# A change to a kernel

A Trainium2 kernel in Tile. Each change is traced through the code before it is run; then its result is given, and at the end why.

## The inputs

From the reference program:

~~~python
kernel_name = 'mk_prb_d2_jaxref_r4_28a8d3'
~~~

The reference program's inputs, by name, type and shape:

~~~text
L0_attn_hidden_states: float32 [4, 512, 512]
L0_attn_position_ids: int32 [4, 512]
L0_attn_q_w: float32 [512, 512]
L0_attn_k_w: float32 [512, 512]
L0_attn_v_w: float32 [512, 512]
L0_attn_o_w: float32 [512, 512]
L0_attn_W1: float32 [32, 16, 16]
L0_attn_b1: float32 [32, 1, 16]
L0_attn_ttt_norm_weight: float32 [32, 16]
L0_attn_ttt_norm_bias: float32 [32, 16]
L0_attn_ttt_lr_weight: float32 [32, 1, 512]
L0_attn_ttt_lr_bias: float32 [32, 1]
L0_attn_learnable_token_idx: float32 [16]
L0_attn_post_norm_weight: float32 [512]
L0_attn_post_norm_bias: float32 [512]
L0_ffn_gate_w: float32 [1408, 512]
L0_ffn_up_w: float32 [1408, 512]
L0_ffn_down_w: float32 [512, 1408]
L0_ffn_gate_s: float32 [1408]
L0_ffn_up_s: float32 [1408]
L0_ffn_down_s: float32 [512]
L1_attn_W_DKV: float32 [512, 128]
L1_attn_b_DKV: float32 [128]
L1_attn_W_UK: float32 [128, 2048]
L1_attn_b_UK: float32 [2048]
L1_attn_W_UV: float32 [128, 2048]
L1_attn_b_UV: float32 [2048]
L1_attn_W_DQ: float32 [512, 384]
L1_attn_b_DQ: float32 [384]
L1_attn_W_UQ: float32 [384, 2048]
L1_attn_b_UQ: float32 [2048]
L1_attn_W_QR: float32 [128, 64]
L1_attn_W_KR: float32 [128, 64]
L1_attn_W_O: float32 [2048, 512]
L1_attn_b_O: float32 [512]
L1_ffn_gate_up_proj: float32 [4, 512, 1024]
L1_ffn_down_proj: float32 [4, 512, 512]
~~~

## The kernel

This version passes the check below. Parts that the changes do not touch are left out, as marked.

~~~python
# ... lines 1 to 5 stand in the diff
from concourse import mybir
from concourse.masks import make_identity
from concourse._compat import with_exitstack
F32 = mybir.dt.float32
AF = mybir.ActivationFunctionType
ALU = mybir.AluOpType
AX = mybir.AxisListType
PSUM = bass.MemoryType.PSUM
P = 128
B, L, HS = 4, 512, 512
NT = B * L
NC = HS // P
NH, HD, K = 32, 16, 16
NM = L // K
NG = 16
W2 = NG * HD
CH = 4
CT = CH * K
NCHUNK = NM // CH
# ... lines 25 to 30 stand in the diff
NI = INTER // P
H, D, KVC, QC, RD = 16, 128, 128, 384, 64
HALF = RD // 2
THETA = 10000.0
NHG = 4
HPG = H // NHG
KQ = P - HALF
E, EI = 4, 512
@with_exitstack
def trunk_kernel(ctx: ExitStack, tc: tile.TileContext, a: dict, out: bass.AP):
    nc = tc.nc
    const = ctx.enter_context(tc.tile_pool(name="const", bufs=1))
    def load(pool, name, shape, src=None, eng=None):
# ... lines 44 to 82 stand in the diff
        ps_pj = px.enter_context(tc.tile_pool(name="b_pspj", bufs=2, space=PSUM))
        ps_ff = px.enter_context(tc.tile_pool(name="b_psff", bufs=2, space=PSUM))
        ps_dn = px.enter_context(tc.tile_pool(name="b_psdn", bufs=1, space=PSUM))
        ps_st = px.enter_context(tc.tile_pool(name="b_psst", bufs=1, space=PSUM))
        quarters = [slice(32 * q, 32 * q + 32) for q in range(4)]
        def mm(out, lhsT, rhs, start=True, stop=True):
# ... lines 89 to 230 stand in the diff
            tcols = slice(u * P, (u + 1) * P)
            def split(ap):
                return ap.rearrange("p (be al h d) -> p be al h d", be=NC, al=4, h=2)
            pk = psum()
            for be in range(NC):
                nc.tensor.transpose(pk[:, be * P : (be + 1) * P], k1[ch][:, be, tcols], ident)
            for h in range(2):
# ... lines 238 to 243 stand in the diff
            for h in range(2):
                nc.vector.tensor_add(
                    view[:, :, h, 64:128].rearrange("p be (al d) -> p be al d", d=HD),
# ... lines 247 to 252 stand in the diff
                    pl,
                    xTs[ch][:, c, tcols],
                    lrw[:, c, :].rearrange("p (al r) -> p r al", r=32)[:, :NS, :],
                    c == 0,
                    c == NC - 1,
                )
            nc.vector.tensor_add(t[:, :, 128:RW], pl, lrb_s)
            nc.scalar.activation(t[:, :, 128:RW], t[:, :, 128:RW], AF.Sigmoid)
            for b2 in range(2):
                for i in range(CH):
                    p0 = b2 * CT + i * K
# ... lines 264 to 269 stand in the diff
            ch, i = divmod(n, CH)
            kv = wk.tile([P, B, RW], F32, tag="kv", name=f"kv_{n}", bufs=3)
            nc.sync.dma_start(out=kv, in_=rows_d[ch][i].rearrange("s t b x -> (s t) b x"))
            def at(t, r):
                return t[r].rearrange("p be (b t) -> p b be t", b=B)[:, :, :, i * K : (i + 1) * K]
            sk = wk.tile([P, B, NC, 2, K], F32, tag="sk", name=f"sk_{n}")
            for h in range(2):
                nc.gpsimd.tensor_scalar_mul(sk[:, :, :, h, :], at(k1[ch], slice(0, P)), m2[:, h : h + 1])
            for al, r in enumerate(quarters):
                nc.gpsimd.tensor_copy(
                    wq_bd[r, :, al, HD:].rearrange("p (b be) t -> p b be t", b=B), at(q1[ch], r)
                )
            km = wk.tile([P, B, 4, 2, HD], F32, tag="km", name=f"km_{n}")
            for h in range(2):
                nc.gpsimd.tensor_scalar_mul(
# ... lines 285 to 289 left out
        def weights_out(n):
# ... lines 291 to 293 left out
            wh = wk.tile([P, NG, 2, HD], F32, tag="wh", name=f"wh_{n}")
# ... lines 295 to 297 left out
        def first_product(n, pre):
            pz = ps_st.tile([P, NG, 2 * HD], F32, tag="pz", name=f"pz_{n}")
# ... lines 300 to 310 left out
        def gradient(n, pz, pre):
# ... lines 312 to 327 left out
            def by_batch(ap):
                return ap.rearrange("p (b al) d -> p b (al d)", b=B)
# ... lines 330 to 343 left out
            nc.vector.scalar_tensor_tensor(u, xh, -1.0 / HD, u, ALU.mult, ALU.add)
            g = wk.tile([P, NG, HD], F32, tag="grad", name=f"grad_{n}")
            nc.vector.tensor_mul(g, u, spread(rl.rearrange("p b al -> p (b al)")))
            return g
        def update(n, g, pre):
            for be, r in enumerate(quarters):
                (nc.vector.tensor_copy if be < 2 else nc.scalar.copy)(g_bd[r, :, be, :], g[r])
            for b in range(B):
                for al, r in enumerate(quarters):
                    mm(
                        wacc[r, b].rearrange("p be d -> p (be d)"),
                        pre["km"][:, 4 * b + al, :],
                        g_bd[:, 4 * b + al].rearrange("p be d -> p (be d)"),
                        False,
                        True,
# ... lines 359 to 367 stand in the diff
            for be, r in enumerate(quarters):
                nc.vector.scalar_tensor_tensor(
                    a_bd[r, :, be, :K],
                    pz[r, :, HD:],
                    1.0,
                    mneg[r].unsqueeze(1).to_broadcast([32, NG, K]),
# ... lines 374 to 384 stand in the diff
                        a_bd[:, 4 * b + al],
                        False,
# ... lines 387 to 393 stand in the diff
            if i == CH - 1:
# ... lines 395 to 403 stand in the diff
                hid[ch] = wk.tile([P, NI, CW], F32, tag="hid", name=f"hid_{ch}", bufs=1)
            pf = ps_ff.tile([P, 2, CW], F32, tag="pf", name=f"pf_{ch}_{i}")
            for j, nm in enumerate(("wg", "wu")):
                w = wk.tile([P, NC, P], F32, tag=nm, name=f"{nm}_{ch}_{i}")
                nc.sync.dma_start(out=w, in_=a[nm][i])
                for c in range(NC):
                    mm(pf[:, j, :], w[:, c, :], xTs[ch][:, c, :], c == 0, c == NC - 1)
            sg = wk.tile([P, CW], F32, tag="sg", name=f"sg_{ch}_{i}")
            nc.scalar.activation(sg, pf[:, 0, :], AF.Silu, scale=gs[:, i : i + 1])
# ... lines 413 to 452 stand in the diff
                half = zb[:, 2 * j : 2 * j + 2].rearrange("p c t -> p (c t)")
                pv = psum()
                mm(pv, ones16, sq[:, 2 * j : 2 * j + 2].rearrange("p c t -> p (c t)"))
                rs = wk.tile([P, 512], F32, tag="pn_rs", name=f"pn_rs_{ch}_{j}", bufs=1)
                nc.scalar.activation(rs, pv, AF.Sqrt, bias=eps_ttt, scale=1.0)
                nc.vector.reciprocal(rs, rs)
                nc.vector.tensor_mul(half, half, rs)
            for be in range(NC):
                nc.scalar.activation(
# ... lines 462 to 472 stand in the diff
                for be in range(NC):
                    mm(pt[:, u : u + 1], sq[:, be, u * P : (u + 1) * P], onesd[:, :1], be == 0, be == NC - 1)
            nc.scalar.activation(rt, pt[:, :2], AF.Sqrt, bias=eps_ttt, scale=1.0)
            nc.vector.reciprocal(rt, rt)
            for u in range(2):
                po = psum()
                for be in range(NC):
                    mm(po, zb[:, be, u * P : (u + 1) * P], wo[:, be, :], be == 0, be == NC - 1)
                t = yf.pop((ch, u))
                nc.vector.scalar_tensor_tensor(t, po, rt[:, u : u + 1], t, ALU.mult, ALU.add)
                for b2 in range(2):
# ... lines 484 to 591 stand in the diff
                    nc.tensor.matmul(
                        po,
                        lhsT=inter[:, i, b * P : (b + 1) * P],
                        rhs=dn[:, i, :],
                        start=(i == 0),
                        stop=(i == EI // P - 1),
                    )
                nc.vector.tensor_add(y[b][:, e, :], po, y[b][:, e, :])
                nc.gpsimd.tensor_add(y[b][:, e, :], y[b][:, e, :], bo)
    with ExitStack() as px:
        one = px.enter_context(tc.tile_pool(name="e_one", bufs=1))
        wk = px.enter_context(tc.tile_pool(name="e_wk", bufs=2))
        ps_pj = px.enter_context(tc.tile_pool(name="e_pspj", bufs=3, space=PSUM))
        ps_sc = px.enter_context(tc.tile_pool(name="e_pssc", bufs=3, space=PSUM))
        ps_tr = px.enter_context(tc.tile_pool(name="e_pstr", bufs=2, space=PSUM))
        scale = 1.0 / math.sqrt(D)
# ... lines 608 to 613 left out
        def head_bias(name, wr):
            bias = load(one, name, [P, H])
            pb = ps_pj.tile([P, L], F32, tag="pj", name=f"pb_{name}")
# ... lines 617 to 623 left out
        for b in range(B):
            pt = ps_tr.tile([P, E, P], F32, tag="tr", name=f"lv_tr_{b}")
# ... lines 626 to 628 left out
        def turned(w, nm):
            pt = ps_tr.tile([P, HPG, P], F32, tag="tr", name=f"ptw_{nm}")
# ... lines 631 to 635 left out
        def group_weights(hg):
# ... lines 637 to 650 left out
            ow = wk.tile([P, HPG, HS], F32, tag="ow", name=f"ow_{hg}", bufs=1)
# ... lines 652 to 673 left out
        def queries_keys(hg, b, h, w):
            nm = f"{hg}_{b}_{h}"
# ... lines 676 to 691 left out
        def softmax(qT, kT, nm):
            pr = wk.tile([P, E, L], F32, tag="pr", name=f"prob_{nm}")
            for i in range(E):
                ps = ps_sc.tile([P, L], F32, tag="sc", name=f"sc_{nm}_{i}")
# ... lines 696 to 703 left out
        def context(pr, b, ctxT, h, nm):
            prT = wk.tile([P, E, L], F32, tag="prT", name=f"prT_{nm}")
            for i in range(E):
                pt = ps_tr.tile([P, E, P], F32, tag="tr", name=f"tr_{nm}_{i}")
# ... lines 708 to 716 left out
        def project_out(hg, b, w, ctxT):
            for e in range(E):
                po = ps_pj.tile([P, HS], F32, tag="pj", name=f"po_{hg}_{b}_{e}")
# ... lines 720 to 731 left out
        ws, cs, qk, probs = {}, {}, {}, {}
        ws[0] = group_weights(0)
        for i in range(len(units) + 2):
            if i < len(units):
                hg, b, h = units[i]
# ... lines 737 to 761 left out
        "tinv": np.tile((np.float32(1.0) / (i + 1).astype(np.float32))[None], (P, 1)),
# ... lines 763 to 767 left out
    hg, bp, h2 = np.meshgrid(np.arange(4), np.arange(2), np.arange(2), indexing="ij")
    head = hg.reshape(-1)[None, :] * 8 + q[:, None] * 2 + h2.reshape(-1)[None, :]
    w1 = inp["L0_attn_W1"][head, r16[:, None]].reshape(P, W2)
    b1 = inp["L0_attn_b1"][head, 0].reshape(P, W2)
    gamma = inp["L0_attn_ttt_norm_weight"][head].reshape(P, W2)
    beta = inp["L0_attn_ttt_norm_bias"][head].reshape(P, W2)
# ... lines 774 to 776 left out
    cols = (np.arange(H)[:, None] * D + perm[None, :]).reshape(-1)
# ... lines 778 to 834 left out
~~~

## The check

Each version is built for the chip and then run in the instruction-level simulator with its race detector on. The run must end, and the outputs must be finite and agree with the reference within bounds. A version can fail by a data race, a semaphore race, a deadlock, NaN or inf, wrong values, a read of memory that it has not written, or a refusal by the build. The simulator fills memory that was never written with NaN and refuses most reads of bytes that still belong to an earlier tile. Tile gives a tile its slot at its first write; tiles of one tag take their slots in the order in which the code first writes them, while other ready work may be reordered; a deadlock over slots is found when the kernel is built. The race detector takes semaphore waits and drains, with what follows from them, as order. Queue order serves between TensorE's matmuls and transposes, except in the row-tile case below; on another engine it does not order a compute instruction's write after an earlier compute instruction's read, whatever the distance. It also counts as data races, when nothing orders them, two engines on one PSUM bank and 32-partition quadrant, reads included; two matmuls from different row tiles of one tiling mode into one bank and quadrant; and two Pool instructions in which different Q7 cores both read or both write the same 16 partitions, the cores being counted from each operand's start partition. A wait on an engine's compute instruction covers its earlier compute instructions. Most reads of SBUF or PSUM bytes last written under another tensor's name are refused, padding included.

## Change 1, to the kernel above

~~~diff
--- before.py
+++ after.py
@@ -1,5 +1,6 @@
 import math
 from contextlib import ExitStack
+from itertools import chain
 import numpy as np
 import concourse.bass as bass
 import concourse.tile as tile
@@ -25,6 +26,8 @@
 CW = B * CT
 NS = 8
 RW = 2 * 64 + 4
+START = 17.0
+STEP_A, STEP_B, STEP_C = 11.0, 4.0, 8.0
 TTT_EPS = 1e-6
 LN_EPS = 1e-5
 INTER = 1408
@@ -44,39 +47,18 @@
         t = pool.tile(shape, F32, tag=name, name=name)
         (eng or nc.sync).dma_start(out=t, in_=a[name] if src is None else src)
         return t
-    def bcast_row(pool, name, n, src=None):
-        t = pool.tile([P, n], F32, tag=name, name=name)
-        row = a[name] if src is None else src
-        nc.gpsimd.dma_start(out=t, in_=row.unsqueeze(0).to_broadcast([P, n]))
-        return t
     ident = const.tile([P, P], F32, tag="ident", name="ident")
     make_identity(nc, ident)
     eps_ln = const.tile([P, 1], F32, tag="eps_ln", name="eps_ln")
     nc.vector.memset(eps_ln, LN_EPS)
     dram = ctx.enter_context(tc.tile_pool(name="dram", bufs=1, space=bass.MemoryType.DRAM))
     yd = dram.tile([B, L, HS], F32, tag="yd", name="yd")
+    xe_d = dram.tile([2 * NCHUNK, P, NC, E, 32], F32, tag="xe_d", name="xe_d")
+    bo = const.tile([P, HS], F32, tag="bo", name="bo")
     eps_ttt = const.tile([P, 1], F32, tag="eps_ttt", name="eps_ttt")
     nc.vector.memset(eps_ttt, TTT_EPS)
     def rows_of(ap, b):
         return ap[b].rearrange("(j e) d -> j e d", e=E)
-    def layernorm_T(src, wk, psp, b, put):
-        st = wk.tile([P, E, 6], F32, tag="ln_st", name=f"ln_st{b}")
-        mv = wk.tile([P, E, 2], F32, tag="ln_mv", name=f"ln_mv{b}")
-        for e in range(E):
-            nc.vector.bn_stats(out=st[:, e, :], in_=src[:, e, :])
-            nc.vector.bn_aggr(out=mv[:, e, :], in_=st[:, e, :])
-        rs = wk.tile([P, E], F32, tag="ln_rs", name=f"ln_rs{b}")
-        nc.scalar.activation(rs, mv[:, :, 1], AF.Sqrt, bias=eps_ln, scale=1.0)
-        nc.vector.reciprocal(rs, rs)
-        for e in range(E):
-            xn = wk.tile([P, HS], F32, tag="ln_xn", name=f"ln_xn{b}_{e}")
-            nc.vector.tensor_scalar(
-                xn, src[:, e, :], mv[:, e, 0:1], rs[:, e : e + 1], ALU.subtract, ALU.mult
-            )
-            pt = psp.tile([P, NC, P], F32, tag="ln_pt", name=f"ln_pt{b}_{e}")
-            for c in range(NC):
-                nc.tensor.transpose(pt[:, c, :], xn[:, c * P : (c + 1) * P], ident)
-            put(e, pt)
     with ExitStack() as px:
         one = px.enter_context(tc.tile_pool(name="b_one", bufs=1))
         wk = px.enter_context(tc.tile_pool(name="b_wk", bufs=2))
@@ -89,142 +71,108 @@
             nc.tensor.matmul(out, lhsT=lhsT, rhs=rhs, start=start, stop=stop, skip_group_check=True)
         def psum():
             return ps_pj.tile([P, 512], F32, tag="pj", name="pj")
-        def norm(ch):
-            xT = wk.tile([P, NC, CW], F32, tag="xT", name=f"xT{ch}", bufs=3)
-            for u in range(2):
-                xt = wk.tile([P, HS], F32, tag="xt", name=f"xt{ch}_{u}")
-                load_rows(xt, a["x"], ch, u)
-                st = wk.tile([P, 6], F32, tag="ln_st", name=f"ln_st{ch}_{u}")
-                mv = wk.tile([P, 2], F32, tag="ln_mv", name=f"ln_mv{ch}_{u}")
-                nc.vector.bn_stats(out=st, in_=xt)
-                nc.vector.bn_aggr(out=mv, in_=st)
-                rs = wk.tile([P, 1], F32, tag="ln_rs", name=f"ln_rs{ch}_{u}")
-                nc.scalar.activation(rs, mv[:, 1:2], AF.Sqrt, bias=eps_ln, scale=1.0)
-                nc.vector.reciprocal(rs, rs)
-                nc.vector.tensor_scalar(xt, xt, mv[:, 0:1], rs, ALU.subtract, ALU.mult)
-                pt = psum().rearrange("p (c t) -> p c t", c=NC)
-                for c in range(NC):
-                    nc.tensor.transpose(pt[:, c, :], xt[:, c * P : (c + 1) * P], ident)
-                nc.scalar.copy(xT[:, :, u * P : (u + 1) * P], pt)
-            return xT
+        xTs, xns = {}, {}
         def load_rows(t, src, ch, u):
             for b2 in range(2):
                 nc.sync.dma_start(
                     out=t[b2 * CT : (b2 + 1) * CT, :], in_=src[2 * u + b2, ch * CT : (ch + 1) * CT, :]
                 )
-        xTs = {0: norm(0)}
+        def row_norm(dst, src, nm):
+            st = wk.tile([P, 6], F32, tag="ln_st", name=f"ln_st{nm}")
+            mv = wk.tile([P, 2], F32, tag="ln_mv", name=f"ln_mv{nm}")
+            nc.vector.bn_stats(out=st, in_=src)
+            nc.vector.bn_aggr(out=mv, in_=st)
+            rs = wk.tile([P, 1], F32, tag="ln_rs", name=f"ln_rs{nm}")
+            nc.scalar.activation(rs, mv[:, 1:2], AF.Sqrt, bias=eps_ln, scale=1.0)
+            nc.vector.reciprocal(rs, rs)
+            nc.vector.tensor_scalar(dst, src, mv[:, 0:1], rs, ALU.subtract, ALU.mult)
+        def transposed(src):
+            pt = psum().rearrange("p (c t) -> p c t", c=NC)
+            for c in range(NC):
+                nc.tensor.transpose(pt[:, c, :], src[:, c * P : (c + 1) * P], ident)
+            return pt
+        def norm_rows(ch):
+            for u in range(2):
+                xt = wk.tile([P, HS], F32, tag="xt", name=f"xt{ch}_{u}", bufs=4)
+                load_rows(xt, a["x"], ch, u)
+                row_norm(xt, xt, f"{ch}_{u}")
+                xns[ch, u] = xt
+        def norm_turn(ch):
+            xTs[ch] = wk.tile([P, NC, CW], F32, tag="xT", name=f"xT{ch}", bufs=3)
+            for u in range(2):
+                nc.scalar.copy(xTs[ch][:, :, u * P : (u + 1) * P], transposed(xns.pop((ch, u))))
+                yield 0.6
+        norm_rows(0)
         wk_w = load(one, "wk", [P, NC, HS], a["wk"].rearrange("(c p) o -> p c o", p=P))
-        wv_w = load(one, "wv", [P, NC, HS], a["wv"].rearrange("(c p) o -> p c o", p=P), nc.scalar)
-        wq_w = load(one, "wq", [P, NC, HS], a["wq"].rearrange("(c p) o -> p c o", p=P))
-        lrw = load(one, "lrw", [P, NC, P], a["lrw"].rearrange("(c p) m -> p c m", p=P), nc.scalar)
-        lrb = bcast_row(one, "lrb", P, a["lrb"].rearrange("p o -> (p o)"))
-        m2 = load(one, "m2", [P, 2])
-        bones = load(one, "bones", [P, P])
-        cmask = load(one, "cmask", [P, 2, K])
-        tinv = load(one, "tinv", [P, K])
-        tok = bcast_row(one, "tok", K)
+        wv_w = load(one, "wv", [P, NC, HS], a["wv"].rearrange("(c p) o -> p c o", p=P))
         def by_head(name):
             return a[name].rearrange("(al r) (be bp h d) -> al r be bp h d", al=4, be=4, bp=2, h=2)[:, 0, :, 0]
-        def channel_row(name):
-            t = one.tile([P, NC, 4, 32], F32, tag=f"{name}_row", name=f"{name}_row")
-            for be in range(NC):
-                row = by_head(name)[:, be].rearrange("al h d -> al (h d)")
-                nc.gpsimd.dma_start(out=t[:, be], in_=row.unsqueeze(0).to_broadcast([P, 4, 32]))
-            return t.rearrange("p be al x -> p (be al x)")
-        def token_rows(name):
-            t = one.tile([P, 4, HD], F32, tag=f"{name}_tok", name=f"{name}_tok")
-            for be in range(NC):
-                for h in range(2):
-                    s = be * 2 + h
-                    nc.sync.dma_start(
-                        out=t[16 * s : 16 * s + 16], in_=by_head(name)[:, be, h].unsqueeze(0).to_broadcast([16, 4, HD])
-                    )
-            return t
-        def by_channel(name):
-            t = one.tile([P, NC], F32, tag=f"{name}_ch", name=f"{name}_ch")
-            for al in range(4):
-                nc.sync.dma_start(out=t[quarters[al], :], in_=by_head(name)[al].rearrange("be h d -> (h d) be"))
-            return t
-        gamma_row = channel_row("gamma")
-        gbeta_row = channel_row("beta")
-        g2 = token_rows("gamma")
-        b0 = token_rows("b1")
+        row = {nm: wk.tile([P, HS], F32, tag="yf", name=f"row_{nm}", bufs=4)[:1] for nm in ("gamma", "beta", "dsc", "small")}
+        rows_small = row["small"][:, : P + K]
+        for name in ("gamma", "beta"):
+            nc.scalar.dma_start(
+                out=row[name].rearrange("o (be al x) -> o be al x", be=NC, al=4),
+                in_=by_head(name).rearrange("al be h d -> be al (h d)").unsqueeze(0),
+            )
+        nc.scalar.dma_start(out=rows_small[:, :P], in_=a["lrb"].rearrange("p o -> o p"))
+        nc.scalar.dma_start(out=rows_small[:, P:], in_=a["tok"].unsqueeze(0))
+        bones = load(one, "bones", [P, P], eng=nc.scalar)
+        m2 = load(one, "m2", [P, 2], eng=nc.scalar)
+        gamma_row = wk.tile([P, HS], F32, tag="xr", name="gamma_row")
+        gbeta_row = one.tile([P, HS], F32, tag="gbeta_row", name="gbeta_row")
+        lrw = load(one, "lrw", [P, NC, P], a["lrw"].rearrange("(c p) m -> p c m", p=P))
+        wq_w = load(one, "wq", [P, NC, HS], a["wq"].rearrange("(c p) o -> p c o", p=P))
+        one_row = one.tile([1, P], F32, tag="one_row", name="one_row")
+        nc.vector.memset(one_row, 1.0)
+        def spread_row(dst, src):
+            pr = psum()[:, : src.shape[-1]]
+            mm(pr, one_row, src)
+            nc.vector.tensor_copy(dst, pr)
+        spread_row(gamma_row, row["gamma"])
+        spread_row(gbeta_row, row["beta"])
+        lrb = one.tile([P, P + K], F32, tag="lrb", name="lrb")
+        spread_row(lrb, rows_small)
+        tok = lrb[:, P:]
+        sel8 = one.tile([NS, P], F32, tag="sel8", name="sel8")
+        tok8 = one.tile([NS, 2, 4, HD], F32, tag="tok8", name="tok8")
+        for h in range(2):
+            r = slice(4 * h, 4 * h + 4)
+            nc.gpsimd.dma_start(
+                out=sel8[r], in_=a["bones"].rearrange("(be h r) p -> h be r p", be=4, h=2)[h, :, 0]
+            )
+            for j, name in enumerate(("gamma", "b1")):
+                nc.gpsimd.dma_start(out=tok8[r, j], in_=by_head(name)[:, :, h].rearrange("al be d -> be al d"))
         w0 = one.tile([P, NC, HD], F32, tag="w0", name="w0")
         for al in range(4):
             for h in range(2):
                 src = a["W1"].rearrange("p (be bp h d) -> p be bp h d", be=4, bp=2, h=2)
                 p0 = 32 * al + 16 * h
-                nc.scalar.dma_start(out=w0[p0 : p0 + 16], in_=src[32 * al : 32 * al + 16, :, 0, h, :])
+                nc.gpsimd.dma_start(out=w0[p0 : p0 + 16], in_=src[32 * al : 32 * al + 16, :, 0, h, :])
+        cmask = load(one, "cmask", [P, 2, K], eng=nc.gpsimd)
+        tinv = load(one, "tinv", [P, K], eng=nc.gpsimd)
+        by_tok = one.tile([P, 2, 4, HD], F32, tag="by_tok", name="by_tok")
         nc.vector.tensor_mul(gbeta_row, gbeta_row, gamma_row)
         nc.vector.tensor_sub(wv_w, wk_w, wv_w)
         nc.vector.tensor_mul(wv_w, wv_w, gamma_row.unsqueeze(1).to_broadcast([P, NC, HS]))
         lrb_s = one.tile([P, NS, 4], F32, tag="lrb_s", name="lrb_s")
-        nc.vector.tensor_copy(lrb_s, lrb.rearrange("p (al r) -> p r al", r=32)[:, :NS, :])
-        nc.vector.tensor_add(tok, tok, tinv)
-        nc.vector.tensor_scalar(tok, tok, 0.0, 1.0 / HD, ALU.max, ALU.mult)
-        ntok = one.tile([P, 1], F32, tag="ntok", name="ntok")
-        nc.vector.tensor_scalar_mul(ntok, tok[:, K - 1 : K], -1.0)
-        m2n = one.tile([P, 2], F32, tag="m2n", name="m2n")
-        nc.vector.tensor_scalar_mul(m2n, m2, ntok)
-        mneg = one.tile([P, K], F32, tag="mneg", name="mneg")
-        nc.vector.tensor_add(mneg, cmask[:, 0, :], cmask[:, 1, :])
-        nc.vector.tensor_mul(mneg, mneg, tok)
-        nc.vector.tensor_mul(g2, g2, g2)
-        def centre(t):
-            s = one.tile([P, 4], F32, tag="cen", name="cen")
-            nc.vector.tensor_reduce(s, t, AX.X, ALU.add)
-            nc.vector.scalar_tensor_tensor(
-                t, s.unsqueeze(2).to_broadcast([P, 4, HD]), -1.0 / HD, t, ALU.mult, ALU.add
-            )
-        centre(w0)
-        centre(b0)
-        wacc = ps_st.tile([P, B, NC, HD], F32, tag="wacc", name="wacc")
-        mm(wacc, ident, w0.unsqueeze(1).to_broadcast([P, B, NC, HD]))
-        gsum = one.tile([P, B, 4, HD], F32, tag="gsum", name="gsum")
-        nc.vector.tensor_scalar_mul(gsum, b0.unsqueeze(1).to_broadcast([P, B, 4, HD]), 1.0 / HD)
-        def zeroed(name, shape):
-            t = one.tile(shape, F32, tag=name, name=name)
-            nc.gpsimd.memset(t, 0.0)
-            return t
-        wq_bd = zeroed("wq_bd", [P, NG, 4, 2 * HD])
-        g_bd = zeroed("g_bd", [P, NG, 4, HD])
-        a_bd = zeroed("a_bd", [P, NG, 4, K + 1])
-        for be, r in enumerate(quarters):
-            nc.vector.tensor_copy(a_bd[r, :, be, K : K + 1], ntok[r].unsqueeze(1).to_broadcast([32, NG, 1]))
-        bias_o = one.tile([P, NG], F32, tag="bias_o", name="bias_o")
-        bsel = one.tile([P, 4], F32, tag="bsel", name="bsel")
-        nc.vector.tensor_add(
-            bsel,
-            bones.rearrange("p (be h t) -> p be h t", be=4, h=2)[:, :, 0, 0],
-            bones.rearrange("p (be h t) -> p be h t", be=4, h=2)[:, :, 1, 0],
-        )
-        b0h = one.tile([P, 4, 2, HD], F32, tag="b0h", name="b0h")
-        for h in range(2):
-            nc.vector.tensor_scalar(b0h[:, :, h, :], b0, m2[:, h : h + 1], 1.0 / HD, ALU.mult, ALU.mult)
-        pb = psum()
-        for b in range(B):
-            for al in range(4):
-                mm(
-                    pb[quarters[b], :NG].rearrange("p (be al) -> p be al", be=4)[:, :, al],
-                    b0h[:, al].rearrange("p h d -> p (h d)"),
-                    bsel,
-                )
-        nc.vector.tensor_copy(bias_o, pb[:, :NG])
+        nc.vector.tensor_copy(lrb_s, lrb[:, :P].rearrange("p (al r) -> p r al", r=32)[:, :NS, :])
+        for _ in norm_turn(0):
+            pass
         rows_d = [dram.tile([CH, NS, K, B, RW], F32, tag=f"rows{ch}", name=f"rows{ch}") for ch in range(NCHUNK)]
         z_d = [dram.tile([NC * P, B, CT], F32, tag=f"z{ch}", name=f"z{ch}") for ch in range(NCHUNK)]
         k1, q1, rows = {}, {}, {}
         def features(ch, w, got, tag, bufs):
-            t = wk.tile([P, NC, CW], F32, tag=tag, name=f"{tag}_{ch}", bufs=bufs)
+            t = got[ch] = wk.tile([P, NC, CW], F32, tag=tag, name=f"{tag}_{ch}", bufs=bufs)
             for be in range(NC):
                 pp = psum()[:, :CW]
                 for c in range(NC):
                     mm(pp, w[:, c, be * P : (be + 1) * P], xTs[ch][:, c, :], c == 0, c == NC - 1)
                 nc.scalar.copy(t[:, be, :], pp)
-            got[ch] = t
+                yield 1.72
         def keys(ch):
-            features(ch, wk_w, k1, "k1", 2)
+            return features(ch, wk_w, k1, "k1", 2)
         def queries(ch):
-            features(ch, wq_w, q1, "q1", 3)
+            return features(ch, wq_w, q1, "q1", 3)
         def token_tile(ch, u):
             t = wk.tile([P, NS, RW], F32, tag="rows", name=f"rows_{ch}_{u}")
             view = t.rearrange("p (be h) x -> p be h x", h=2)
@@ -238,6 +186,7 @@
                 nc.scalar.copy(
                     view[:, :, h, 0:64].rearrange("p be (al d) -> p be al d", d=HD), split(pk)[:, :, :, h, :]
                 )
+            yield 0.6
             pv = psum()
             for c in range(NC):
                 mm(pv, xTs[ch][:, c, tcols], wv_w[:, c, :], c == 0, c == NC - 1)
@@ -247,6 +196,7 @@
                     split(pv)[:, :, :, h, :],
                     split(gbeta_row)[:, :, :, h, :],
                 )
+            yield 3.43
             pl = psum()[:, : NS * 4].rearrange("p (s al) -> p s al", s=NS)
             for c in range(NC):
                 mm(
@@ -264,6 +214,7 @@
                     nc.sync.dma_start(
                         out=rows_d[ch][i, :, :, 2 * u + b2, :].rearrange("s t x -> t s x"), in_=t[p0 : p0 + K]
                     )
+            yield 1.0
         def spread(ap):
             return ap.unsqueeze(2).to_broadcast([P, NG, HD])
         def prepare(n):
@@ -359,9 +310,14 @@
                     )
             flat = gsum.rearrange("p b al d -> p (b al) d")
             nc.vector.scalar_tensor_tensor(flat, g, ntok, flat, ALU.mult, ALU.add)
-        zch = {}
-        def emit_out(n, g, pz, wh):
-            ch, i = divmod(n, CH)
+        zch, zbs = {}, {}
+        def queries_out(n, wh):
+            po = ps_st.tile([P, NC, 4, K + 1], F32, tag="pso", name=f"pso_{n}")
+            for b, r in enumerate(quarters):
+                for be in range(NC):
+                    mm(po[r, be, :, :K], wh[:, 4 * b + be, :], wq_bd[:, 4 * b + be, :, HD:], be == 0, False)
+            return po
+        def out_operands(n, g, pz):
             gh = wk.tile([P, NG, 2, HD], F32, tag="gh", name=f"gh_{n}")
             for h in range(2):
                 nc.gpsimd.tensor_scalar_mul(gh[:, :, h, :], g, m2[:, h : h + 1])
@@ -374,11 +330,11 @@
                     ALU.add,
                     ALU.mult,
                 )
-            po = ps_st.tile([P, NC, 4, K + 1], F32, tag="pso", name=f"pso_{n}")
-            for b, r in enumerate(quarters):
-                for be in range(NC):
-                    mm(po[r, be, :, :K], wh[:, 4 * b + be, :], wq_bd[:, 4 * b + be, :, HD:], be == 0, False)
-                for al in range(4):
+            return gh
+        def emit_out(n, po, gh):
+            ch, i = divmod(n, CH)
+            for al in range(4):
+                for b, r in enumerate(quarters):
                     mm(
                         po[r, :, al, :],
                         gh[:, 4 * b + al].rearrange("p h d -> p (h d)"),
@@ -387,7 +343,7 @@
                         True,
                     )
             if i == 0:
-                zch[ch] = wk.tile([P, NG, CT], F32, tag="zch", name=f"zch_{ch}")
+                zch[ch] = wk.tile([P, NG, CT], F32, tag="zch", name=f"zch_{ch}", bufs=1)
             flat = po.rearrange("p be al t -> p (be al) t")
             nc.vector.tensor_add(zch[ch][:, :, i * K : (i + 1) * K], flat[:, :, :K], spread(bias_o))
             nc.vector.tensor_add(bias_o, bias_o, flat[:, :, K])
@@ -395,9 +351,12 @@
                 dst = z_d[ch].rearrange("(x hd) b t -> hd x b t", hd=32)
                 for b, r in enumerate(quarters):
                     nc.sync.dma_start(out=dst[:, :, b, :], in_=zch[ch][r])
-        gs = load(one, "gs", [P, NI])
-        us = load(one, "us", [P, NI])
-        dsc = bcast_row(one, "dsc", HS)
+                zbs[ch] = wk.tile([P, NC, CW], F32, tag="zb", name=f"zb_{ch}", bufs=1)
+                nc.sync.dma_start(out=zbs[ch], in_=z_d[ch].rearrange("(be p) b t -> p be (b t)", p=P))
+        gs = load(one, "gs", [P, NI], eng=nc.gpsimd)
+        us = load(one, "us", [P, NI], eng=nc.gpsimd)
+        dsc = one.tile([P, HS], F32, tag="dsc", name="dsc")
+        nc.gpsimd.dma_start(out=row["dsc"], in_=a["dsc"].unsqueeze(0))
         hid, yf = {}, {}
         def gate_up(ch, i):
             if i == 0:
@@ -413,40 +372,79 @@
             nc.vector.scalar_tensor_tensor(
                 hid[ch][:, i, :], pf[:, 1, :], us[:, i : i + 1], sg, ALU.mult, ALU.mult
             )
+            yield 3.43
         def down(ch, u):
             xr = wk.tile([P, HS], F32, tag="xr", name=f"xr_{ch}_{u}")
             load_rows(xr, a["x"], ch, u)
             pd = ps_dn.tile([P, HS], F32, tag="pd", name=f"pd_{ch}_{u}")
             for i in range(NI):
-                w = wk.tile([P, HS], F32, tag="wd", name=f"wd_{ch}_{u}_{i}", bufs=3)
+                w = wk.tile([P, HS], F32, tag="wd", name=f"wd_{ch}_{u}_{i}", bufs=4)
                 nc.sync.dma_start(out=w, in_=a["wd"][i * P : (i + 1) * P, :])
                 mm(pd, hid[ch][:, i, u * P : (u + 1) * P], w, i == 0, i == NI - 1)
+                if i in (3, 7):
+                    yield 3.43
             t = wk.tile([P, HS], F32, tag="yf", name=f"yf_{ch}_{u}", bufs=4)
             nc.vector.tensor_mul(t, pd, dsc)
             nc.gpsimd.tensor_add(xr, xr, brow)
             nc.gpsimd.tensor_add(t, t, xr)
             yf[ch, u] = t
-        gamma_ch = by_channel("gamma")
-        beta_ch = by_channel("beta")
-        pnw = load(one, "pnw", [P, NC])
-        pnb = load(one, "pnb", [P, NC])
-        wo = load(one, "wo", [P, NC, HS], a["wo"].rearrange("(c p) o -> p c o", p=P))
+            yield 2.57
+        ch8 = one.tile([NS, 4, 32], F32, tag="ch8", name="ch8")
+        for j, name in enumerate(("gamma", "beta")):
+            nc.gpsimd.dma_start(
+                out=ch8[4 * j : 4 * j + 4], in_=by_head(name).rearrange("al be h d -> be al (h d)")
+            )
+        by_ch = one.tile([P, NS], F32, tag="by_ch", name="by_ch")
+        gamma_ch, beta_ch = by_ch[:, :NC], by_ch[:, NC:]
+        pnw = load(one, "pnw", [P, NC], eng=nc.gpsimd)
+        pnb = load(one, "pnb", [P, NC], eng=nc.gpsimd)
+        wo = one.tile([P, NC, HS], F32, tag="wo", name="wo")
         ones16 = one.tile([P, P], F32, tag="ones16", name="ones16")
         nc.vector.tensor_scalar_mul(ones16, bones, 1.0 / HD)
         onesd = one.tile([P, P], F32, tag="onesd", name="onesd")
         nc.vector.memset(onesd, 1.0 / HS)
-        pr = psum()
-        for c in range(NC):
-            pnb_b = wk.tile([P, P], F32, tag="pnb_b", name=f"pnb_b{c}")
-            nc.vector.tensor_copy(pnb_b, pnb[:, c : c + 1].to_broadcast([P, P]))
-            mm(pr, pnb_b, wo[:, c, :], c == 0, c == NC - 1)
         brow = one.tile([P, HS], F32, tag="brow", name="brow")
-        nc.vector.tensor_copy(brow, pr)
-        for c in range(NC):
-            nc.vector.tensor_scalar_mul(wo[:, c, :], wo[:, c, :], pnw[:, c : c + 1])
+        def finish_constants():
+            nc.sync.dma_start(out=wo, in_=a["wo"].rearrange("(c p) o -> p c o", p=P))
+            spread_row(dsc, row["dsc"])
+            pt = psum()[:, :NS]
+            nc.tensor.transpose(pt, ch8.rearrange("s al x -> s (al x)"), ident[:NS, :NS])
+            nc.vector.tensor_copy(by_ch, pt)
+            yield 1.0
+            pr = psum()
+            for c in range(NC):
+                pnb_b = wk.tile([P, P], F32, tag="pnb_b", name=f"pnb_b{c}")
+                nc.vector.tensor_copy(pnb_b, pnb[:, c : c + 1].to_broadcast([P, P]))
+                mm(pr, pnb_b, wo[:, c, :], c == 0, c == NC - 1)
+            nc.vector.tensor_copy(brow, pr)
+            for c in range(NC):
+                nc.vector.tensor_scalar_mul(wo[:, c, :], wo[:, c, :], pnw[:, c : c + 1])
+            yield 3.43
+        ones32 = one.tile([P, P], F32, tag="ones32", name="ones32")
+        nc.vector.memset(ones32, 1.0 / 32)
+        buv16 = one.tile([H, D], F32, tag="buv16", name="buv16")
+        nc.gpsimd.dma_start(out=buv16, in_=a["b_UV"].rearrange("(h d) -> h d", d=D))
+        buv_b = one.tile([P, H, 32], F32, tag="buv_b", name="buv_b")
+        nc.gpsimd.dma_start(out=bo, in_=a["b_O"].unsqueeze(0).to_broadcast([P, HS]))
+        def value_bias(hg):
+            if hg == 0:
+                pt = psum()[:, :H]
+                nc.tensor.transpose(pt, buv16, ident[:H, :H])
+                nc.vector.tensor_copy(buv_b, pt.unsqueeze(2).to_broadcast([P, H, 32]))
+            pb = psum()
+            for h, r in enumerate(quarters):
+                w = wk.tile([P, HS], F32, tag="wd", name=f"wob_{hg}_{h}", bufs=4)
+                nc.sync.dma_start(out=w, in_=a["W_O"][(4 * hg + h) * D : (4 * hg + h + 1) * D, :])
+                mm(pb[r], buv_b[:, 4 * hg + h, :], w)
+            part = wk.tile([P, HS], F32, tag="xt", name=f"bo_part{hg}", bufs=4)
+            nc.vector.tensor_copy(part, pb)
+            yield 1.3
+            pb = psum()
+            mm(pb, ones32, part)
+            nc.vector.tensor_add(bo, pb, bo)
+            yield 0.86
         def finish(ch):
-            zb = wk.tile([P, NC, CW], F32, tag="zb", name=f"zb_{ch}", bufs=1)
-            nc.sync.dma_start(out=zb, in_=z_d[ch].rearrange("(be p) b t -> p be (b t)", p=P))
+            zb = zbs.pop(ch)
             sq = wk.tile([P, NC, CW], F32, tag="pn_sq", name=f"pn_sq_{ch}", bufs=1)
             nc.scalar.activation(sq, zb, AF.Square)
             for j in range(2):
@@ -462,11 +460,13 @@
                     zb[:, be], zb[:, be], AF.Identity, bias=beta_ch[:, be : be + 1], scale=gamma_ch[:, be : be + 1]
                 )
             nc.gpsimd.tensor_add(zb, zb, q1[ch])
+            yield 1.72
             pm = psum()[:, :CW]
             for be in range(NC):
                 mm(pm, onesd, zb[:, be], be == 0, be == NC - 1)
             nc.vector.tensor_sub(zb, zb, pm.unsqueeze(1).to_broadcast([P, NC, CW]))
             nc.scalar.activation(sq, zb, AF.Square)
+            yield 1.72
             pt = psum()
             rt = wk.tile([P, 2], F32, tag="pn_rt", name=f"pn_rt_{ch}")
             for u in range(2):
@@ -484,108 +484,190 @@
                     nc.sync.dma_start(
                         out=yd[2 * u + b2, ch * CT : (ch + 1) * CT, :], in_=t[b2 * CT : (b2 + 1) * CT, :]
                     )
-        keys(0)
-        queries(0)
-        for u in range(2):
-            token_tile(0, u)
+                xt = wk.tile([P, HS], F32, tag="xt", name=f"x1_{ch}_{u}", bufs=4)
+                row_norm(xt, t, f"1_{ch}_{u}")
+                xns[ch, u] = xt
+                yield 4.4
+            for u in range(2):
+                xs = wk.tile([P, NC, E, 32], F32, tag="xs", name=f"xs_{ch}_{u}")
+                nc.scalar.copy(xs, transposed(xns.pop((ch, u))).rearrange("p c (j e) -> p c e j", e=E))
+                nc.sync.dma_start(out=xe_d[2 * ch + u], in_=xs)
+                yield 0.6
+        def between(ch):
+            fin = finish(ch - 1) if ch > 0 else iter(())
+            for i in range(NI):
+                yield from gate_up(ch, i)
+                if i == NI - 3:
+                    yield from take(fin, 1)
+            if ch == 0:
+                yield from finish_constants()
+            nxt = iter(())
+            if ch + 1 < NCHUNK:
+                nxt = chain(
+                    norm_turn(ch + 1), keys(ch + 1), token_tile(ch + 1, 0), token_tile(ch + 1, 1), queries(ch + 1)
+                )
+            extra = value_bias(ch - 1) if 1 <= ch <= NHG else iter(())
+            for u in range(2):
+                dn = down(ch, u)
+                for j in range(3):
+                    yield from take(nxt, 2)
+                    yield from take(dn, 1)
+                    yield from take(fin, 1)
+            yield from extra
+            yield from nxt
+            done.add(ch + 1)
+            yield from fin
+            if ch + 2 < NCHUNK:
+                norm_rows(ch + 2)
+        def take(it, k):
+            for _ in range(k):
+                v = next(it, None)
+                if v is not None:
+                    yield v
+        done = {0}
+        work = chain(*(between(ch) for ch in range(NCHUNK)))
+        due = 0.0
+        def fill(us):
+            nonlocal due
+            due += us
+            while due > 0 and (v := next(work, None)) is not None:
+                due -= v
+        norm_rows(1)
+        for _ in chain(keys(0), token_tile(0, 0), token_tile(0, 1), queries(0)):
+            pass
+        nc.vector.tensor_add(tok, tok, tinv)
+        nc.vector.tensor_scalar(tok, tok, 0.0, 1.0 / HD, ALU.max, ALU.mult)
+        ntok = one.tile([P, 1], F32, tag="ntok", name="ntok")
+        nc.vector.tensor_scalar_mul(ntok, tok[:, K - 1 : K], -1.0)
+        m2n = one.tile([P, 2], F32, tag="m2n", name="m2n")
+        nc.vector.tensor_scalar_mul(m2n, m2, ntok)
+        mneg = one.tile([P, K], F32, tag="mneg", name="mneg")
+        nc.vector.tensor_add(mneg, cmask[:, 0, :], cmask[:, 1, :])
+        nc.vector.tensor_mul(mneg, mneg, tok)
+        pt = psum()[:, :P]
+        mm(pt, sel8, tok8.rearrange("s j al d -> s (j al d)"))
+        nc.vector.tensor_copy(by_tok.rearrange("p j al d -> p (j al d)"), pt)
+        g2, b0 = by_tok[:, 0], by_tok[:, 1]
+        nc.vector.tensor_mul(g2, g2, g2)
+        def centre(t):
+            s = one.tile([P, 4], F32, tag="cen", name="cen")
+            nc.vector.tensor_reduce(s, t, AX.X, ALU.add)
+            nc.vector.scalar_tensor_tensor(
+                t, s.unsqueeze(2).to_broadcast([P, 4, HD]), -1.0 / HD, t, ALU.mult, ALU.add
+            )
+        centre(w0)
+        centre(b0)
+        wacc = ps_st.tile([P, B, NC, HD], F32, tag="wacc", name="wacc")
+        mm(wacc, ident, w0.unsqueeze(1).to_broadcast([P, B, NC, HD]))
+        gsum = one.tile([P, B, 4, HD], F32, tag="gsum", name="gsum")
+        nc.vector.tensor_scalar_mul(gsum, b0.unsqueeze(1).to_broadcast([P, B, 4, HD]), 1.0 / HD)
+        def zeroed(name, shape):
+            t = one.tile(shape, F32, tag=name, name=name)
+            nc.gpsimd.memset(t, 0.0)
+            return t
+        wq_bd = zeroed("wq_bd", [P, NG, 4, 2 * HD])
+        g_bd = zeroed("g_bd", [P, NG, 4, HD])
+        a_bd = zeroed("a_bd", [P, NG, 4, K + 1])
+        for be, r in enumerate(quarters):
+            nc.vector.tensor_copy(a_bd[r, :, be, K : K + 1], ntok[r].unsqueeze(1).to_broadcast([32, NG, 1]))
+        bias_o = one.tile([P, NG], F32, tag="bias_o", name="bias_o")
+        bsel = one.tile([P, 4], F32, tag="bsel", name="bsel")
+        nc.vector.tensor_add(
+            bsel,
+            bones.rearrange("p (be h t) -> p be h t", be=4, h=2)[:, :, 0, 0],
+            bones.rearrange("p (be h t) -> p be h t", be=4, h=2)[:, :, 1, 0],
+        )
+        b0h = one.tile([P, 4, 2, HD], F32, tag="b0h", name="b0h")
+        for h in range(2):
+            nc.vector.tensor_scalar(b0h[:, :, h, :], b0, m2[:, h : h + 1], 1.0 / HD, ALU.mult, ALU.mult)
+        pb = psum()
+        for b in range(B):
+            for al in range(4):
+                mm(
+                    pb[quarters[b], :NG].rearrange("p (be al) -> p be al", be=4)[:, :, al],
+                    b0h[:, al].rearrange("p h d -> p (h d)"),
+                    bsel,
+                )
+        nc.vector.tensor_copy(bias_o, pb[:, :NG])
+        fill(START)
         pre = prepare(0)
         for n in range(NM):
-            ch, i = divmod(n, CH)
             wh = weights_out(n)
             pz = first_product(n, pre)
+            po = queries_out(n, wh)
             g = gradient(n, pz, pre)
+            gh = out_operands(n, g, pz)
+            fill(STEP_A)
             update(n, g, pre)
-            emit_out(n, g, pz, wh)
-            more = ch + 1 < NCHUNK
-            if i == 0:
-                if more:
-                    xTs[ch + 1] = norm(ch + 1)
-                for j in range(6):
-                    gate_up(ch, j)
-            elif i == 1:
-                if more:
-                    keys(ch + 1)
-                for j in range(6, NI):
-                    gate_up(ch, j)
-            elif i == 2:
-                if more:
-                    for u in range(2):
-                        token_tile(ch + 1, u)
-                    queries(ch + 1)
-                down(ch, 0)
-            else:
-                if ch > 0:
-                    finish(ch - 1)
-                down(ch, 1)
+            fill(STEP_B)
+            emit_out(n, po, gh)
+            fill(STEP_C)
             if n + 1 < NM:
+                while (n + 1) // CH not in done:
+                    fill(1.0)
                 pre = prepare(n + 1)
-        finish(NCHUNK - 1)
-    ypool = ctx.enter_context(tc.tile_pool(name="ypool", bufs=1))
+        import sys; rest=list(work); print("REST", sum(rest), file=sys.stderr)
+        for _ in chain(rest, finish(NCHUNK - 1)):
+            pass
+    ypool = ctx.enter_context(tc.tile_pool(name="ypool", bufs=1, reuse_waits="tile"))
     y = [ypool.tile([P, E, HS], F32, tag=f"y{b}", name=f"y{b}") for b in range(B)]
-    for b in range(B):
-        nc.sync.dma_start(out=y[b], in_=rows_of(yd, b))
-    lat = ctx.enter_context(tc.tile_pool(name="lat", bufs=1))
+    lat = ctx.enter_context(tc.tile_pool(name="lat", bufs=1, reuse_waits="tile"))
     ckv = lat.tile([P, B, L], F32, tag="ckv", name="ckv")
     cq = lat.tile([P, QC // P, B, L], F32, tag="cq", name="cq")
-    with tc.tile_pool(name="d_one", bufs=1) as one, tc.tile_pool(
-        name="d_wk", bufs=2
+    with tc.tile_pool(name="d_one", bufs=1, reuse_waits="tile") as one, tc.tile_pool(
+        name="d_wk", bufs=2, reuse_waits="tile"
     ) as wk, tc.tile_pool(name="d_ps", bufs=2, space=PSUM) as psp:
-        wdkv = load(one, "W_DKV", [P, NC, KVC], a["W_DKV"].rearrange("(c p) o -> p c o", p=P))
-        wdq = load(one, "W_DQ", [P, NC, QC], a["W_DQ"].rearrange("(c p) o -> p c o", p=P))
-        bdkv = load(one, "b_DKV", [P, 1])
-        bdq = load(one, "b_DQ", [P, QC // P])
-        bo = bcast_row(one, "b_O", HS)
-        xe = one.tile([P, NC, E, B, P], F32, tag="xe", name="xe")
-        buv = load(one, "b_UV", [P, H], a["b_UV"].rearrange("(h p) -> p h", p=P))
-        buv_b = one.tile([P, H, P], F32, tag="buv_b", name="buv_b")
-        nc.vector.tensor_copy(buv_b, buv.unsqueeze(2).to_broadcast([P, H, P]))
-        pbo = psp.tile([P, HS], F32, tag="po", name="pbo")
-        for h in range(H):
-            ow = wk.tile([P, HS], F32, tag="ow_h", name=f"ow_{h}")
-            nc.scalar.dma_start(out=ow, in_=a["W_O"][h * D : (h + 1) * D, :])
-            nc.tensor.matmul(pbo, lhsT=buv_b[:, h, :], rhs=ow, start=(h == 0), stop=(h == H - 1))
-        nc.vector.tensor_add(bo, pbo, bo)
+        xe = one.tile([P, 2 * NCHUNK, NC, E, 32], F32, tag="xe", name="xe")
+        for k in range(2 * NCHUNK):
+            nc.sync.dma_start(out=xe[:, k], in_=xe_d[k])
+        wdkv = load(one, "W_DKV", [P, NC, KVC], a["W_DKV"].rearrange("(c p) o -> p c o", p=P), nc.gpsimd)
+        wdq = load(one, "W_DQ", [P, NC, QC], a["W_DQ"].rearrange("(c p) o -> p c o", p=P), nc.gpsimd)
+        bdkv = load(one, "b_DKV", [P, 1], eng=nc.gpsimd)
+        bdq = load(one, "b_DQ", [P, QC // P], eng=nc.gpsimd)
         def weights(e):
             gu = wk.tile([P, NC, 2 * EI], F32, tag="gu", name=f"gu_{e}")
             nc.sync.dma_start(out=gu, in_=a["gu"][e].rearrange("(c p) o -> p c o", p=P))
             dn = wk.tile([P, EI // P, HS], F32, tag="dn", name=f"dn_{e}")
             nc.scalar.dma_start(out=dn, in_=a["dn"][e].rearrange("(c p) o -> p c o", p=P))
             return gu, dn
+        def product(e, ps, w, col):
+            for c in range(NC):
+                nc.tensor.matmul(
+                    ps, lhsT=w[:, c, col : col + P], rhs=xe[:, :, c, e, :], start=(c == 0), stop=(c == NC - 1)
+                )
+        def by_chunk(ap):
+            return ap.rearrange("p (k b j) -> p k b j", k=NCHUNK, b=B)
+        def by_batch(ap):
+            return ap.rearrange("p b (k j) -> p k b j", k=NCHUNK)
+        ws = {0: weights(0)}
         for b in range(B):
-            def put(e, pt, b=b):
-                nc.scalar.copy(xe[:, :, e, b, :], pt)
-            layernorm_T(y[b], wk, psp, b, put)
+            nc.sync.dma_start(out=y[b], in_=rows_of(yd, b))
         for e in range(E):
-            gu, dn = weights(e)
-            def product(ps, w, col):
-                for c in range(NC):
-                    nc.tensor.matmul(
-                        ps,
-                        lhsT=w[:, c, col : col + P],
-                        rhs=xe[:, c, e].rearrange("p b j -> p (b j)"),
-                        start=(c == 0),
-                        stop=(c == NC - 1),
-                    )
             for m in range(1 + QC // P):
-                pl = psp.tile([P, B * P], F32, tag="ln_pt", name=f"lat_{e}_{m}")
-                src = pl.rearrange("p (b j) -> p b j", b=B)
+                pl = psp.tile([P, B * P], F32, tag="pl", name=f"lat_{e}_{m}")
+                cols = slice(e * P, (e + 1) * P)
                 if m == 0:
-                    product(pl, wdkv, 0)
-                    nc.vector.tensor_scalar_add(ckv[:, :, e * P : (e + 1) * P], src, bdkv)
+                    product(e, pl, wdkv, 0)
+                    dst, bias = ckv[:, :, cols], bdkv
                 else:
-                    product(pl, wdq, (m - 1) * P)
-                    nc.vector.tensor_scalar_add(
-                        cq[:, m - 1, :, e * P : (e + 1) * P], src, bdq[:, m - 1 : m]
-                    )
+                    product(e, pl, wdq, (m - 1) * P)
+                    dst, bias = cq[:, m - 1, :, cols], bdq[:, m - 1 : m]
+                nc.vector.tensor_scalar_add(by_batch(dst), by_chunk(pl), bias)
+        for e in range(E):
+            gu, dn = ws.pop(e)
+            if e + 1 < E:
+                ws[e + 1] = weights(e + 1)
             inter = wk.tile([P, EI // P, B * P], F32, tag="inter", name=f"inter_{e}")
             for i in range(EI // P):
                 pg = psp.tile([P, B * P], F32, tag="pg", name=f"epg_{e}_{i}")
-                product(pg, gu, i * P)
+                product(e, pg, gu, i * P)
                 pu = psp.tile([P, B * P], F32, tag="pu", name=f"epu_{e}_{i}")
-                product(pu, gu, EI + i * P)
+                product(e, pu, gu, EI + i * P)
                 sg = wk.tile([P, B * P], F32, tag="sg", name=f"esg_{e}_{i}")
                 nc.scalar.activation(sg, pg, AF.Silu)
-                nc.vector.tensor_mul(inter[:, i, :], pu, sg)
+                nc.vector.tensor_mul(
+                    by_batch(inter[:, i].rearrange("p (b j) -> p b j", b=B)), by_chunk(pu), by_chunk(sg)
+                )
             for b in range(B):
                 po = psp.tile([P, HS], F32, tag="po", name=f"epo_{e}_{b}")
                 for i in range(EI // P):
~~~

### Trace

1. Hunks in order.
   - Imports and constants: `chain`, `START`, `STEP_A..C`.
   - Const/DRAM: `xe_d` (DRAM), `bo` in `const`. `bcast_row` and `layernorm_T` go.
   - Norm: split into `norm_rows` (tag `xt`, 4 slots) and `norm_turn` (tag `xT`, 3).
   - Setup: broadcasts become K=1 or K=8 matmuls through `pj`. Row tiles borrow tag `yf`, and `gamma_row` borrows `xr`.
   - `features`, `token_tile`, `gate_up`, `down` and `finish` become generators.
   - `emit_out`: split into `queries_out`, `out_operands`, `emit_out`. `zch` drops to one slot, and `zb` is loaded early.
   - `finish_constants` and `value_bias` are new. `finish` also produces normalised x1 into `xe_d`.
   - Driver: `between`, `take`, `fill`.
   - Last phase: `xe` layout `[P, 16, NC, E, 32]`, `by_chunk`/`by_batch`, pools with `reuse_waits="tile"`.

2. Setup rows. `row[...]` takes four `yf` slots. First writes are gamma, beta, small, then dsc. `row["dsc"]` is read by `spread_row(dsc, row["dsc"])` in `finish_constants`, which `between(0)` runs before any `down`, hence before `yf_0_0` asks for a slot. `rows_small` covers 128+16 columns, both DMA-written, and `lrb` is [P,144]. `gamma_row` holds an `xr` slot; its last reader is the `wv_w` multiply, long before `xr_0_1`.

3. `by_tok`: does the selector reproduce the old layout? Row 4h+be of `sel8` is the `bones` row of block 2be+h, and `tok8` row 4h+be holds `by_head[:, be, h]`. The old code filled partitions 16s..16s+15 with s = be*2+h. Since `ones16` is `bones` times 1/HD, `bones` is used as a block of ones, so the sum picks one row. Width 2·4·16 = 128 matches `pt`. `ch8` transposes to partition al·32+h·16+d and column 4j+be, as `by_channel` had it.

4. Can `finish(ch-1)` reach `zbs.pop` before `emit_out` sets it? Step costs: `between(0)` = 37.73 + 4.43 + 25.02 + 18.86 = 86.04. Chunks 1–4 cost 37.73+13.44+25.02+18.86+2.16 = 97.21 each, chunks 5 and 6 cost 95.05, and chunk 7 costs 70.03. `zbs[ch]` is set at fill total 17+23(4ch+3)+15 = 101+92ch. `fin` is first pulled after nine gate steps, 30.87.
   - ch 0: set at 101, wanted at 86.04+30.87 = 116.9.
   - ch 1: set at 193, wanted at 214.
   - ch 3: set at 377, wanted at 408.
   - ch 6: set near 654, wanted near 696.
   
   `due` carries overshoot, so at most one step (4.4) runs early. The key exists each time. `finish(7)` comes after the last `emit_out`.

5. `zb` has one slot: is the old tile's last reader coded before the new write? `zb_{ch-1}` is last read in `fin` step 4, pulled at u=0, j=2, about 63 into `between(ch)`. For ch=1 that is 149 against 193. For ch=5 it is 538 against 561. For ch=7 it is 728 against about 745, plus the extra `fill(1.0)` calls. All readers come first, so no slot cycle.

6. `while (n + 1) // CH not in done: fill(1.0)`. At n=23 the total is 569 and the cost 569.93; one more fill gives due 0.07, and the next pull runs `done.add(6)`. At n=27 a few fills reach 664.98. `work` still holds items, so the loop ends.

7. `xt` ring, four slots: 0_0, 0_1, 1_0, 1_1, 2_0, 2_1, x1_0_0, x1_0_1, part0, 3_0, 3_1. `part0` needs 2_0's slot, which `norm_turn(2)` read at the first `take(nxt, 2)`. 3_1 needs x1_0_0's, read in `fin` step 5. 4_0 follows x1_0_1's reader likewise. `k1` (two slots): keys(ch+2) lie about 46 into `between(ch+1)`, for ch=0 at 132, while `prepare(3)` is coded by 86. `yf` holds at most four live tiles. `pj` is drained before every yield that ends a use, and `pd` is one per `down`.

8. `po` accumulation. `queries_out` starts with be==0 per quadrant, clearing that quadrant's bits in the bank; later be values overwrite. `emit_out` then adds with start False; column K has a clear bit and is overwritten once. The Trainium skill's PSUM page keeps groups in different quadrants independent, so swapping the `al` and `b` loops is harmless. `po_{n}` is first written after the reads of `po_{n-1}` in code. `wq_bd` and `a_bd` are rewritten only after their readers.

9. `value_bias`: four heads each write 32 identical rows in their own quadrant. The copy covers all 128 partitions, and `ones32` (1/32) sums to one bias per column. hg runs 0..3 for ch 1..4, covering 16 heads. `bo` is DMA-written earlier, and each vector add has one PSUM input.

10. `xe` order. Chunk row t = b2·64 + token, so "(j e)" gives j = b2·16 + jj. Columns of `xe[:, :, c, e, :]` run (ch, u, b2, jj) = (k, b, j) with 8·4·16 = 512, one bank. `by_batch` sends k·16+j to the global group index, which matches "(j e)" in `rows_of`. `inter` uses the same map for `pu` and `sg`. The weight prefetch needs two slots and has two.

11. Space. PSUM: pj 2, pf 2, pd 1, and pz, wacc, pso make eight banks; the last phase also uses eight. SBUF in the first phase: const 2,624; one 67,968; printed wk tags 135,872; together 206,464 bytes. Against about 208 KiB (212,992), 6,528 remain for scratch in the gradient lines left out, such as `u` and `xh` (2,048 each in two slots if shaped like `grad`). The total cannot be formed; a refusal for space stays possible.

12. `import sys` and the print of `REST` only run the remaining generator eagerly through `list(work)`; they emit no differing instruction. What `reuse_waits="tile"` does to the waits is left open here.

13. Weighing: no printed line gives a race, a slot cycle or an unwritten read. The riskiest new access is `zbs.pop(ch)` with a one-slot `zb`; the pull at `i == NI - 3` and the counts of steps 4 and 5 close it. The remaining doubt is SBUF room. A pass is the forecast.

Verdict before the run: it passes the check (chance of passing: 70 in 100).

### Result

The version passed the check.

## Why change 1 passed

A near version read memory that it had not written, or went out of bounds:

~~~text
RuntimeError: Attempt to read data for sbuf tensor q1_7_7403 (id: 1122) accessed memory that's potentially conflicting with
  - q1_4_4331 (line 165, id: 669)
~~~

From that version to this one:

~~~diff
--- before.py
+++ after.py
@@ -516,4 +516,5 @@
             yield from extra
             yield from nxt
+            done.add(ch + 1)
             yield from fin
             if ch + 2 < NCHUNK:
@@ -524,4 +525,5 @@
                 if v is not None:
                     yield v
+        done = {0}
         work = chain(*(between(ch) for ch in range(NCHUNK)))
         due = 0.0
@@ -602,6 +604,9 @@
             fill(STEP_C)
             if n + 1 < NM:
+                while (n + 1) // CH not in done:
+                    fill(1.0)
                 pre = prepare(n + 1)
-        for _ in chain(work, finish(NCHUNK - 1)):
+        import sys; rest=list(work); print("REST", sum(rest), file=sys.stderr)
+        for _ in chain(rest, finish(NCHUNK - 1)):
             pass
     ypool = ctx.enter_context(tc.tile_pool(name="ypool", bufs=1, reuse_waits="tile"))
~~~

The weak place is `pre = prepare(n + 1)` at a chunk boundary. `features` registers its tile before filling it (`t = got[ch] = wk.tile(...)`), one `be` block per yield, so `q1[ch]` exists while incomplete.

`prepare(28)` is the tightest case. Without the loop, fills total 17 + 23·28 = 661. Pulled work stands at 661.54, because `queries(7)` spans 658.10 to 664.98 in steps of 1.72. Blocks 0 and 1 are written; 2 and 3 are not. With `q1` at `bufs=3`, `q1_7` likely shares `q1_4`'s slot.

The near version lacks the `while (n + 1) // CH not in done` loop. Its message has `q1_7_7403` conflicting with `q1_4_4331`, which fits. The reader is not named; likely it is `at(q1[ch], r)` in `prepare`, since `finish(7)` runs after all other work.

Here the loop's one `fill(1.0)` before `prepare(24)` has raised the total to 662 and the pulled work to 663.26, so only block 3 is missing. The loop needs three more `fill(1.0)` calls: the second pulls that block, and the third makes the next pull, which runs `done.add(7)`, placed after `yield from nxt`. At `prepare(24)` all four blocks were already written (569.93 pulled for 569), so the near version survived there. The deciding rule is the checker's, shown by the message: most reads of bytes last written under another tensor's name are refused.

On a chip. No chip run of this version is shown, and a pass in the simulator leaves that open.

The trace in hindsight. Step 6 met the deciding loop and its counts are right, but it tested only whether the loop ends, not which read it holds back. Step 13 is false in "The riskiest new access is `zbs.pop(ch)`": that pop trails its write by about 16 to 42 cost units, while `prepare(28)` falls 3.98 short of 664.98 without the loop. Step 5 is false in "For ch=7 it is 728": `between(7)` has no `nxt`, so the fourth `fin` step starts at 664.98 + 55.00 = 719.98, still ahead of the write. Step 7 is loose in "`4_0` follows `x1_0_1`'s reader likewise": four `xt` tiles before `4_0` comes `3_1`. The pass settles step 11's doubt on space, which rested on left-out lines, and, for the simulator only, step 12's on `reuse_waits`.

To carry over. When work is cut into generator steps paced by a cost budget, compare the budget at every boundary with the step that finishes the tile the consumer reads next; where the consumer stands outside those steps and the tile is registered before it is filled, the read has to be held back until that step has run, by the budget itself or by an explicit guard such as `done`.
